# A change to a kernel

A Trainium2 kernel in raw Bass. Each change is traced through the code before it is run; then its result is given, and at the end why.

## The inputs

The reference program's inputs, by name, type and shape:

~~~text
x: float32 [16, 64, 512]
ctx_1024: float32 [16, 1601, 512]
mask_1x1xSxS2_ik0: int32 [1, 1, 64, 1601]
L0_xattn_w_q: float32 [512, 512]
L0_xattn_w_k: float32 [512, 512]
L0_xattn_w_v: float32 [512, 512]
L0_xattn_w_o: float32 [512, 512]
L0_attn_w_qkv: float32 [512, 1536]
L0_attn_b_qkv: float32 [1536]
L0_attn_a_q: float32 [32, 16]
L0_attn_b_q: float32 [16, 32]
L0_attn_a_v: float32 [32, 16]
L0_attn_b_v: float32 [16, 32]
L0_attn_w_proj: float32 [512, 512]
L0_attn_b_proj: float32 [512]
L0_ffn_wg1: float32 [512, 128]
L0_ffn_bg1: float32 [128]
L0_ffn_wg2: float32 [128, 40]
L0_ffn_bg2: float32 [40]
L0_ffn_We: float32 [20, 512, 512]
L0_ffn_be: float32 [20, 512]
~~~

## The kernel

This version passes the check below. Parts that the changes do not touch are left out, as marked.

~~~python
import concourse.bass as bass
from concourse import mybir
from contextlib import ExitStack
class Tally:
    def __init__(self, sem):
        self.sem, self.n = sem, 0
    def on(self, ins):
        self.n += 1
        ins.then_inc(self.sem, 1)
        return ins
def perceiver(nc, t, out):
    f32, f32r, i32, u32 = mybir.dt.float32, mybir.dt.float32r, mybir.dt.int32, mybir.dt.uint32
    ALU, ACT, AX = mybir.AluOpType, mybir.ActivationFunctionType, mybir.AxisListType
    NB, D, T, CW, PW, NC_, E, X8 = 16, 512, 1024, 416, 96, 4, 20, 15
    EPS = 1e-5
    SCALE = 32.0 ** -0.5
    R, X, EARLY, SPLIT, RW = 8, 6, 4, 9, D + 4
    LAST = E + X8
    root = ExitStack()
    with root:
        def sem(name):
            return root.enter_context(nc.semaphore(name))
        def sb(name, shape, dt=f32, es=root):
            return es.enter_context(nc.sbuf_tensor(name, shape, dt))
# ... lines 25 to 31 stand in the diff
        mv = sb("mv", [128, 8, 2])
        rstd = sb("rstd", [128, 8])
        ident = cst[:, 0:128]
# ... lines 35 to 39 left out
        raw = sb("raw", [128, 2, 4, D])
        wh = [[sb(f"wh0{j}", [128, 4, D], f32r) for j in range(2)]]
        mbd = sb("mbd", [128, 2, 128])
        lasting = ExitStack()
        wk = [sb(f"wk{j}", [128, 4, D], f32r, lasting) for j in range(2)]
# ... lines 45 to 69 left out
        xn = sb("xn", [128, 2, D], f32, first)
        first.close()
        second = ExitStack()
        pp = sb("pp", [128, 8 * D + PW], f32, second)
# ... lines 74 to 78 left out
        xu = [sb(f"xu{j}", [128, 4, T], f32r) for j in range(2)]
        wh.append([sb(f"wh1{j}", [128, 4, D], f32r) for j in range(2)])
        bro = sb("bro", [128, D + 4 * 4 + 40])
        g1 = [sb(f"g1{j}", [128, 4, 128], f32r) for j in range(2)]
        gw = sb("gw", [128, 24])
        nbias = sb("nbias", [128, 8])
        bproj, bcol, bg2 = bro[:, 0:D], bro[:, D:D + 16], bro[:, D + 16:D + 36]
        mid = ExitStack()
        kT = sb("kT", [128, 4, T], f32, mid)
        wh.append([sb(f"wh2{j}", [128, 4, D], f32r, mid) for j in range(2)])
        v2 = sb("v2", [128, 8, D], f32, mid)
# ... lines 90 to 98 stand in the diff
        be = sb("be", [E, D])
        hT = sb("hT", [128, T])
        pr = sb("pr", [128, 8, E])
# ... lines 102 to 108 left out
        sel = mbd[:, :, :].rearrange("p j n -> p (j n)")[:, 0:8 * E].rearrange("p (i e) -> p i e", e=E)
# ... lines 110 to 120 left out
        cs2 = sb("cs2", [128, 676])
        wr = sb("wr", [128, 6, 4, D])
        xi = sb("xi", [128, 6, RW])
# ... lines 124 to 130 stand in the diff
        xo = [xflat[1][:, j * 1024:(j + 1) * 1024].rearrange("p (h k n) -> p h k n", h=2, k=4) for j in range(2)]
        wraws = [raw[:, r] for r in range(2)] + [wr[:, r] for r in range(6)]
        wsplit = [[v[:, :, :] for v in wh[1]], [v[:, :, :] for v in wh[0]],
                  [xflat[0][:, j * 2048:(j + 1) * 2048].rearrange("p (k n) -> p k n", k=4) for j in range(2)]]
        upper, ones = cs2[:, 0:128], cs2[:, 128:256]
        tri, ks, e128, esh, jg = cs2[0:E, 256:296], cs2[0:E, 300:307], cs2[:, 320:340], cs2[:, 340:360], \
            cs2[0:1, 360:660]
        place_of = cs2[:, 660:676].bitcast(u32).rearrange("p (c i) -> p c i", c=2)
# ... lines 139 to 146 stand in the diff
        S = {n: sem(n) for n in names}
        d_we = [sem(f"d_we{i}") for i in range(R)]
        d_xi = [sem(f"d_xi{i}") for i in range(X)]
# ... lines 150 to 152 left out
        d_raw = (S["d_raw0"], S["d_raw1"])
# ... lines 154 to 159 left out
        def turn4(pe, bank, of, n=128):
# ... lines 161 to 163 left out
        def kview(bank):
            return bank[:, :].rearrange("p (k n) -> p k n", k=4)
# ... lines 166 to 178 left out
        uses = [("q", m) for m in range(4)] + [("k", g) for g in range(4)] + [("q", 4 + m) for m in range(4)]
# ... lines 180 to 203 left out
        def tensor(pe):
# ... lines 205 to 283 left out
            def spread(n):
                pe.wait_ge(S["v_o"], n)
                for p8 in range(8):
                    half, j = divmod(p8, 4)
# ... lines 288 to 371 left out
            def weight_lora(j, k):
# ... lines 373 to 375 left out
                last.then_inc(S["p_wl"], 1)
# ... lines 377 to 381 left out
            def project(i, w, bank):
                for k in range(4):
                    last = mm3(pe, bank[:, :], [v[:, k, i * 128:(i + 1) * 128] for v in xu],
                               [v[:, k, :] for v in w], k == 0, k == 3)
                return last
            def out_tile(i):
                if i % 2:
                    pe.wait_ge(S["g_h"], i // 2 - 1)
                else:
                    pe.wait_ge(S["v_h"], EARLY + i // 2 - 1)
                pe.wait_ge(*before("o", i))
                project(i, wh[0], pb[bank_of("o", i)]).then_inc(S["p_o"], 1)
            def turn_norm(i):
                pe.wait_ge(S["a_nx"], i + 1)
                if i >= 2:
                    pe.wait_ge(S["v_n2"], i - 1)
                elif i == 1:
                    pe.wait_ge(S["v_wl"], 1)
                turn4(pe, pb[3 + i % 2], lambda k: xall[:, i, k * 128:(k + 1) * 128]).then_inc(S["p_n"], 1)
            def queries2(hf, m):
                pe.wait_ge(S["v_n2"], 4 * hf + 4)
                pe.wait_ge(S["v_wl"], 4)
                pe.wait_ge(*before("qd", 4 * hf + m))
                feature_major(m, hf, wh[1], pb[bank_of("qd", 4 * hf + m)]).then_inc(S["p_qd"], 1)
            def keys2(hf, m):
                pe.wait_ge(S["v_w2"], 1)
                pe.wait_ge(*before("kT", 4 * hf + m))
                feature_major(m, hf, wh[2], pb[bank_of("kT", 4 * hf + m)]).then_inc(S["p_kT"], 1)
# ... lines 410 to 416 stand in the diff
                weight_lora(0, k)
            pe.wait_ge(S["s_bar"], BARRIER)
            out_tile(4)
            out_tile(5)
            turn_norm(0)
# ... lines 422 to 432 stand in the diff
            turn_norm(3)
            out_tile(7)
            for m in range(4):
                queries2(0, m)
# ... lines 437 to 460 stand in the diff
                            for j in range(4):
                                r, n, g = slice(32 * j, 32 * j + 32), 64 * (2 * i + b2), 2 * half + c
                                last = pe.matmul(scores2[64 * c:64 * c + 64, j, 2 * half + b2, :], q2[r, g, n:n + 64],
                                                 kT[r, g, n:n + 64], start=True, stop=True)
                last.then_inc(S["p_sc"], 1)
            def a_turn(i):
                for h in range(2):
                    pe.wait_ge(S["g_p2"], 2 * i + h + 1)
                    if i:
                        pe.wait_ge(S["a_t2"], 2 * i - 1 + h)
                    for j in range(4):
                        last = pe.transpose(pb[2 + h][:, j * 128:(j + 1) * 128],
                                            p2[i % 2][:, 4 * h + j].rearrange("p b k -> p (b k)"), ident)
# ... lines 474 to 501 stand in the diff
                    pe.wait_ge(S["a_nx"], 8 + i + 1)
                    pe.wait_ge(*before("n2", i))
                    turn4(pe, pb[bank_of("n2", i)], lambda k: xrow[:, i, k * 128:(k + 1) * 128]).then_inc(S["p_n2"], 1)
                else:
                    pe.wait_ge(S["v_g1"], 1)
                    pe.wait_ge(S["v_n2"], 8 + 4 * i + 4)
                    pe.wait_ge(*before("g1", i))
                    for k in range(4):
                        last = mm3(pe, pb[bank_of("g1", i)][:, :], [w[:, k, :] for w in g1],
                                   [v[:, k, i * 512:(i + 1) * 512] for v in xu], k == 0, k == 3)
                    last.then_inc(S["p_g1"], 1)
            for step in range(STEPS):
# ... lines 514 to 577 left out
            for j in range(X8):
                guards.append(pe.If(more > j))
                guards[-1].__enter__()
# ... lines 581 to 605 stand in the diff
            n = place.index(((what, i), bank[what, i]))
            for use, b in reversed(place[:n]):
                if b == bank[what, i]:
                    return read(*use)
            return S["s_bar"], BARRIER
        def last_of(b):
            return read(*[use for use, at in place if at == b][-1])
        def we_split(eng, n):
            eng.wait_ge(S["a_we"], n + 1)
            if n in (0, 2):
                eng.wait_ge(S["g_we"], n // 2 + 1)
            else:
                eng.wait_ge(S["v_we"], 1 if n == 1 else n - 1)
        def scalar(act):
            def copy(dst, src):
                return act.activation(dst, src, ACT.Copy)
            def weight_hi(dst, src, arrived):
                act.wait_ge(*arrived)
                copy(dst[0][:, :, :], src).then_inc(S["a_w"], 1)
            def turn_x(i):
# ... lines 626 to 628 left out
                copy(xt[0][:, :, (i % 4) * 128:(i % 4 + 1) * 128], kview(pb[5 + i % 2])).then_inc(S["a_xt"], 1)
            def context(n):
# ... lines 631 to 635 left out
                copy(chi[:, :, columns(n)], craw[:, :, :]).then_inc(S["a_ctx"], 1)
            def k_part(n, g):
# ... lines 638 to 640 left out
                copy(kk[:, g, :], at("k", 4 * n + g)[:, 0:CW]).then_inc(S["a_k"], 1)
            def queries(hf):
                for m in range(4):
                    act.wait_ge(S["p_q"], 4 * hf + m + 1)
                    copy(qc[:, m, hf * 512:(hf + 1) * 512], at("q", 4 * hf + m)[:, :]).then_inc(S["a_q"], 1)
# ... lines 646 to 648 left out
            def redo():
                act.drain().then_inc(S["s_redo"], 1)
                for i in range(EARLY):
                    act.wait_ge(S["s_redo"], REDONE + 4 * i)
                    early_hi(i).then_inc(S["s_redo"], 1)
            def cross(seg):
                for n in range(16 * seg, 16 * seg + NB + 1):
# ... lines 656 to 676 left out
                    def value(j):
# ... lines 678 to 684 left out
                        copy(vv[:, j % 4, :], at("v", j)[:, :]).then_inc(S["a_v"], 1)
                    for g in range(4):
                        if g % 2 == 0:
                            value(made(n) + g // 2)
                        for p8 in (2 * g, 2 * g + 1):
                            b = n - 16 * seg
                            bias = nmn[:, s, p8:p8 + 1] if seg else nm[:, b, p8:p8 + 1]
# ... lines 692 to 701 left out
                    if not seg and 0 <= n - SPLIT < EARLY:
                        act.wait_ge(S["v_o"], 2 * (n - SPLIT) + 2)
                        early_hi(n - SPLIT).then_inc(S["a_h"], 1)
# ... lines 705 to 722 left out
            for seg in range(1, NC_):
                guards.append(act.If(count > seg))
# ... lines 725 to 729 left out
                guards.pop().__exit__(None, None, None)
            act.drain().then_inc(S["s_bar"], 1)
# ... lines 732 to 740 stand in the diff
                act.activation(q2[:, m, hf * 512:(hf + 1) * 512], pb[bank_of("qd", 4 * hf + m)][:, :], ACT.Identity,
                               bias=bl[:, m:m + 1]).then_inc(S["a_qd"], 1)
            def keys2(hf, m):
                act.wait_ge(S["p_kT"], 4 * hf + m + 1)
                act.activation(kT[:, m, hf * 512:(hf + 1) * 512], pb[bank_of("kT", 4 * hf + m)][:, :], ACT.Identity,
                               bias=bcol[:, 4 + m:5 + m]).then_inc(S["a_kT"], 1)
            def first_hi(i):
                dst = xu[0][:, :, i * 128:(i + 1) * 128].rearrange("p c (b q) -> p c b q", b=2)
# ... lines 749 to 757 stand in the diff
                act.activation(dst, x_sb[:, i, :], ACT.Identity, bias=nbias[:, i:i + 1],
                               scale=rstd[:, i:i + 1]).then_inc(S["a_nx"], 1)
            def norm_hi(i):
                act.wait_ge(S["p_n"], i + 1)
                copy(xu[0][:, :, i * 128:(i + 1) * 128], kview(pb[3 + i % 2])).then_inc(S["a_n"], 1)
            for i in range(EARLY, 8):
# ... lines 764 to 766 left out
            norm(0, 0, xall[:, 0, :])
            norm(1, 1, xall[:, 1, :])
            weight_lora(0, 2)
# ... lines 770 to 775 stand in the diff
            norm(5, 5, xall[:, 5, :])
            norm_hi(2)
            norm_hi(3)
            norm(6, 6, xall[:, 6, :])
            norm(7, 7, xall[:, 7, :])
            queries2(0, 0)
# ... lines 782 to 803 stand in the diff
                    act.wait_ge(S["p_g1"], 2)
                else:
                    act.wait_ge(S["p_y"], n - 2)
                copy(wsplit[n % 3][0], wraws[n % R]).then_inc(S["a_we"] if n < E else S["a_wx"], 1)
            def gelu(hf):
                act.wait_ge(S["d_g1"], 32)
                act.wait_ge(S["p_g1"], hf + 1)
# ... lines 811 to 859 stand in the diff
            for h in range(2):
                act.wait_ge(S[f"d_s0{h}"], 64)
                copy(xrow[:, 4 * h:4 * h + 4, D:D + 1], mg[:, 4 * h:4 * h + 4, 1:2])
                act.activation(xrow[:, 4 * h:4 * h + 4, D + 1:D + 2].bitcast(u32),
                               place_of[:, 1, 4 * h:4 * h + 4].unsqueeze(2), ACT.Copy).then_inc(S["a_mk"], 1)
            def turn_tokens(n):
# ... lines 866 to 872 left out
                copy(xo[0][:, n % 2], kview(pb[5 + n % 2])).then_inc(S["a_xo"], 1)
            def block_of(n):
# ... lines 875 to 887 left out
                act.activation(yo[n % 4], pb[3 + n % 2][:, :], ACT.Identity,
                               scale=xi[:, n % X, D:D + 1]).then_inc(S["a_y"], 1)
# ... lines 890 to 900 left out
        def vector(dve):
            own = Tally(S["v_own"])
            def rest(dst, src, hi):
                return dve.tensor_tensor(dst, src, hi.bitcast(f32), ALU.subtract)
            def weight_lo(dst, src, n):
                dve.wait_ge(S["a_w"], n)
                rest(dst[1][:, :, :], src, dst[0][:, :, :]).then_inc(S["v_w"], 1)
# ... lines 908 to 911 left out
            def variance(i, n):
                dve.wait_ge(own.sem, own.n)
                dve.tensor_scalar(rstd[:, i:i + n], mv[:, i:i + n, 1], EPS, None, ALU.add).then_inc(S["v_var"], 1)
            def norm(i, dst):
                return dve.tensor_scalar(dst, x_sb[:, i, :], mv[:, i, 0:1], rstd[:, i:i + 1], ALU.subtract, ALU.mult)
# ... lines 917 to 953 left out
            def turn_x(i):
                dve.wait_ge(S["a_xt"], i + 1)
                pv, c = kview(pb[5 + i % 2]), slice((i % 4) * 128, (i % 4 + 1) * 128)
# ... lines 957 to 1020 left out
            def cross(seg):
# ... lines 1022 to 1024 left out
                for n in range(16 * seg, 16 * seg + NB + 1):
# ... lines 1026 to 1054 left out
                    for p8 in range(8):
                        if p8 == 4 and b + 1 < NB:
                            context(n + 1)
                            if not seg and 0 <= n - 1 - SPLIT < EARLY:
                                dve.wait_ge(S["a_h"], n - SPLIT)
                                early_lo(n - 1 - SPLIT).then_inc(S["v_h"], 1)
# ... lines 1061 to 1070 left out
                        if p8 % 2 and seg:
                            c = slice(p8 - 1, p8 + 1)
                            dve.wait_ge(S["v_max"], 8 * n + p8 + 1)
                            dve.tensor_tensor(cor[:, s, c], nmn[:, s, c], nm[:, b, c],
                                              ALU.subtract).then_inc(S["v_cor"], 1)
# ... lines 1076 to 1104 left out
            for j in range(2):
                dve.tensor_tensor(mbd[:, j, :], mbd[:, j, :], ident, ALU.add).then_inc(S["v_lora"], 1)
# ... lines 1107 to 1129 left out
            def stat(i):
# ... lines 1131 to 1134 left out
                own.on(dve.tensor_scalar(rstd[:, i:i + 1], mv[:, i:i + 1, 1], EPS, None, ALU.add))
                dve.tensor_scalar(nbias[:, i:i + 1], mv[:, i:i + 1, 0], -1.0, None, ALU.mult).then_inc(S["v_r"], 1)
            def first_lo(i):
                dve.wait_ge(S["a_h"], i + 1)
                hi, lo = [v[:, :, i * 128:(i + 1) * 128].rearrange("p c (b q) -> p c b q", b=2) for v in xu]
# ... lines 1140 to 1146 stand in the diff
                dve.tensor_scalar(q2[:, m, hf * 512:(hf + 1) * 512], pb[bank_of("qd", 4 * hf + m)][:, :],
                                  bl[:, m:m + 1], None, ALU.add).then_inc(S["v_qd"], 1)
            def norm_lo(i):
                dve.wait_ge(S["a_n"], i + 1)
                c = slice(i * 128, (i + 1) * 128)
                rest(xu[1][:, :, c], kview(pb[3 + i % 2]), xu[0][:, :, c]).then_inc(S["v_n2"], 1)
# ... lines 1153 to 1162 stand in the diff
                dve.wait_ge(S["v_x1"], i + 1)
                stat(i)
# ... lines 1165 to 1174 left out
            out_add(4)
            out_add(5)
# ... lines 1177 to 1201 stand in the diff
                own.on(dve.tensor_reduce(mx2[:, s, :].rearrange("p (j t) -> p j t", j=4), scores2, AX.X, ALU.max))
                dve.wait_ge(own.sem, own.n)
                if i >= 2:
                    dve.wait_ge(S["p_t2"], 2 * (i - 2) + 2)
                mx = mx2[:, s, :].rearrange("p (j h b) -> p j h b", j=4, h=2)
                for h in range(2):
# ... lines 1208 to 1222 stand in the diff
                    own.on(dve.tensor_reduce(ls2[:, i % 3, :], p2[i % 2].rearrange("p t b k -> p (t b) k"), AX.X,
# ... lines 1224 to 1231 stand in the diff
                                      ALU.add).then_inc(S["v_x2"], 1)
                    dve.wait_ge(S["v_x2"], i + 1)
# ... lines 1234 to 1249 stand in the diff
            def we_lo(n):
                dve.wait_ge(S["a_we"] if n < E else S["a_wx"], n + 1 if n < E else n - E + 1)
                dve.tensor_tensor(wsplit[n % 3][1], wraws[n % R], wsplit[n % 3][0].bitcast(f32),
                                  ALU.subtract).then_inc(S["v_we"] if n < E else S["v_wx"], 1)
            we_lo(1)
            def chain(ins):
                own.on(ins)
# ... lines 1257 to 1260 left out
            chain(dve.tensor_tensor(pr[:, :, :], lg, bg2.unsqueeze(1).to_broadcast(wide), ALU.add))
            chain(dve.tensor_reduce(sg[:, :], pr[:, :, :], AX.X, ALU.max))
            dve.tensor_tensor(pr[:, :, :], pr[:, :, :], sg[:, :].unsqueeze(2).to_broadcast(wide),
                              ALU.subtract).then_inc(S["v_lg"], 1)
# ... lines 1265 to 1282 left out
            dve.tensor_tensor(sel[:, :, :], m12[:, 0, :, :], m12[:, 1, :, :], ALU.add).then_inc(S["v_sel"], 1)
            dve.wait_ge(S["v_sel"], 1)
            dve.tensor_reduce(pre[:, 8, :], sel[:, :, :].rearrange("p i e -> p e i"), AX.X,
                              ALU.add).then_inc(S["v_pre"], 1)
            dve.memset(pre[:, 0, :], 0.0)
            own.on(dve.tensor_copy(pre[:, 1, :], sel[:, 0, :]))
            for i in range(1, 7):
                dve.wait_ge(own.sem, own.n)
                ins = dve.tensor_tensor(pre[:, i + 1, :], pre[:, i, :], sel[:, i, :], ALU.add)
                if i < 6:
                    own.on(ins)
                else:
                    ins.then_inc(S["v_pre"], 1)
# ... lines 1296 to 1299 left out
            dve.tensor_scalar(orep[:, :], ones[0:E, :], sm[0:E, 9:10], None, ALU.mult).then_inc(S["v_orep"], 1)
# ... lines 1301 to 1322 left out
            dve.tensor_tensor(gt[:, :, :], gt[:, :, :], pr[:, :, :], ALU.mult).then_inc(S["v_gt"], 1)
# ... lines 1324 to 1355 left out
            for n, i in enumerate(BY_DVE):
                dve.wait_ge(d_ga[i], 16)
                for c in range(2):
                    if c:
                        dve.wait_ge(S["v_out"], 2 * n + 1)
                    dve.tensor_tensor(x_sb[:, i, :], x_sb[:, i, :], yga[:, i, c, :], ALU.add).then_inc(S["v_out"], 1)
        BY_DVE, BY_POOL = (0, 2, 3, 5, 7), (1, 4, 6)
        def gpsimd(pool):
# ... lines 1364 to 1374 left out
            def redo():
                pool.drain().then_inc(S["s_redo"], 1)
            def cross(seg):
                for n in range(16 * seg, 16 * seg + NB):
                    for p8 in range(8):
                        pool.wait_ge(S["v_rl"], 4 * n + p8 // 2 + 1)
                        pool.tensor_scalar(frame(p8), frame(p8), rl[:, n % 2, p8:p8 + 1], None,
                                           ALU.mult).then_inc(S["g_pn"], 1)
# ... lines 1383 to 1401 left out
            def first_lo(i):
                pool.wait_ge(S["a_h"], i + 1)
                hi, lo = [v[:, :, i * 128:(i + 1) * 128].rearrange("p c (b q) -> p c b q", b=2) for v in xu]
                pool.tensor_tensor(lo, acct[:, 2 * i:2 * i + 2, :].rearrange("p b (c q) -> p c b q", c=4),
                                   hi.bitcast(f32), ALU.subtract).then_inc(S["g_h"], 1)
            own = Tally(S["g_ln"])
            def factors(n, i):
                pool.wait_ge(S["v_r"], n + 1)
                alone(pool.tensor_tensor(rstd[:, i:i + 1], rstd[:, i:i + 1], cst[:, 140:141], ALU.pow))
                pool.tensor_tensor(nbias[:, i:i + 1], nbias[:, i:i + 1], rstd[:, i:i + 1],
                                   ALU.mult).then_inc(S["g_r"], 1)
            first_lo(5)
            factors(0, 0)
            factors(1, 1)
            first_lo(7)
            for i in range(2, 8):
                factors(i, i)
            pool.wait_ge(S["d_par"], 32)
            for i in range(8):
# ... lines 1421 to 1438 stand in the diff
                        ins = pool.tensor_tensor(wsplit[0][1][:, k, :], wraws[0][:, k, :],
                                                 wsplit[0][0][:, k, :].bitcast(f32), ALU.subtract)
                    if i == 7:
                        ins.then_inc(S["g_we"], 1)
            pool.wait_ge(S["a_we"], 3)
            pool.wait_ge(d_we[2], 16)
            pool.tensor_tensor(wsplit[2][1], wraws[2], wsplit[2][0].bitcast(f32), ALU.subtract).then_inc(S["g_we"], 1)
# ... lines 1446 to 1472 left out
            for n, i in enumerate(BY_POOL):
                pool.wait_ge(d_ga[i], 16)
                for c in range(2):
                    if c:
                        pool.wait_ge(S["g_out"], 2 * n + 1)
                    pool.tensor_tensor(x_sb[:, i, :], x_sb[:, i, :], yga[:, i, c, :], ALU.add).then_inc(S["g_out"], 1)
        cleared = [(7 * j, 7) for j in range(5)]
        Z_ALL = 16 * (4 * len(cleared) + 1)
        def sync(sp):
# ... lines 1482 to 1486 left out
            sp.dma_start(raw[:, 0], t["wq"]).then_inc(d_raw[0], 16)
            sp.dma_start(x_sb[:, 4:8, :], xv[4:8].rearrange("i p d -> p i d")).then_inc(d_x[1], 16)
            sp.dma_start(raw[:, 1], t["wk"]).then_inc(d_raw[1], 16)
# ... lines 1490 to 1507 left out
            def cross(seg, chunk):
                if seg == 1:
                    sp.wait_ge(S["p_o"], EARLY)
# ... lines 1511 to 1513 left out
                for b in range(NB - 1):
                    context(16 * seg + b + 1, b + 1, chunk)
                    if seg == 0 and b == 2:
                        sp.wait_ge(S["g_zero"], 1)
                        for first_, n_ in cleared:
                            for k in range(4):
                                sp.dma_start(t["xg"][first_ * 128:(first_ + n_) * 128,
                                                     k * 128:(k + 1) * 128].rearrange("(a p) n -> p a n", p=128),
                                             zero[:, :].unsqueeze(1).to_broadcast([128, n_, 128])).then_inc(
                                    S["d_z"], 16)
                        sp.dma_start(t["xg"][:, D:RW], t["empty"]).then_inc(S["d_z"], 16)
                    if seg == 0 and b == 4:
                        sp.wait_ge(S["v_w"], 3)
                        sp.dma_start(raw[:, 0], t["wo"]).then_inc(d_raw[0], 16)
                    if seg == 0 and b == 5:
                        sp.dma_start(raw[:, 1], t["w2q"]).then_inc(d_raw[1], 16)
                    if seg == 0 and b == 7:
                        sp.wait_ge(S["v_w"], 4)
                        sp.dma_start(raw[:, 0], t["w2k"]).then_inc(d_raw[0], 16)
# ... lines 1533 to 1536 left out
            sp.dma_start(raw[:, 0], t["wv"]).then_inc(d_raw[0], 16)
# ... lines 1538 to 1545 left out
            while guards:
                if len(guards) == 1:
                    sp.drain().then_inc(S["s_redo"], 1)
                    sp.wait_ge(S["s_redo"], BARRIER)
                    sp.dma_start(x_sb[:, 0:EARLY, :], xv[0:EARLY].rearrange("i p d -> p i d")).then_inc(S["s_redo"], 16)
# ... lines 1551 to 1555 left out
            sp.wait_ge(S["p_wl"], 4)
            sp.dma_start(raw[:, 1], t["w2v"]).then_inc(d_raw[1], 16)
            sp.wait_ge(S["v_w2"], 1)
            sp.dma_start(raw[:, 0], t["wproj"]).then_inc(d_raw[0], 16)
            def load_weight(n):
                if n >= LAST:
                    return
                r = n % R
# ... lines 1564 to 1572 stand in the diff
                    sp.dma_start(wraws[r], t["We"][n]).then_inc(d_we[r], 16)
                else:
                    expert = sp.value_load(ji[0:1, n - E:n - E + 1], min_val=0, max_val=E - 1)
                    sp.dma_start(wraws[r], t["We"][bass.ds(expert, 1)].rearrange(
                        "a p k n -> (a p) k n")).then_inc(d_we[r], 16)
            sp.wait_ge(S["p_n"], 8)
# ... lines 1579 to 1585 stand in the diff
                load_weight(n)
            load_weight(R + 1)
# ... lines 1588 to 1645 left out
def kernel(**inputs):
# ... lines 1647 to 1651 left out
    NC, CW, K = 4, 416, 1601
# ... lines 1653 to 1726 left out
~~~

## The check

Each version is built for the chip and then run in the instruction-level simulator with its race detector on. The run must end, and the outputs must be finite and agree with the reference within bounds. A version can fail by a data race, a semaphore race, a deadlock, NaN or inf, wrong values, a read of memory that it has not written, or a refusal by the build. The simulator fills memory that was never written with NaN and refuses most reads of bytes that still belong to an earlier tile. The race detector takes semaphore waits and drains, with what follows from them, as order. Queue order serves between TensorE's matmuls and transposes, except in the row-tile case below; on another engine it does not order a compute instruction's write after an earlier compute instruction's read, whatever the distance. It also counts as data races, when nothing orders them, two engines on one PSUM bank and 32-partition quadrant, reads included; two matmuls from different row tiles of one tiling mode into one bank and quadrant; and two Pool instructions in which different Q7 cores both read or both write the same 16 partitions, the cores being counted from each operand's start partition. A wait on an engine's compute instruction covers its earlier compute instructions. Most reads of SBUF or PSUM bytes last written under another tensor's name are refused, padding included.

## Change 1, to the kernel above

~~~diff
--- before.py
+++ after.py
@@ -25,7 +25,8 @@
         banks = root.enter_context(nc.psum_tensor("bank", [128, 8, 512], f32))
         pb = [banks[:, i, :] for i in range(8)]
         scores, turned = banks[:, 4:8, 0:CW], banks[:, 4:8, CW:CW + 64]
-        scores2, turned2 = banks[:, 4:8, 0:256].rearrange("p j (t k) -> p j t k", t=4), banks[:, 4:6, 256:512]
+        scores2, turned2 = banks[:, 4:8, 0:256].rearrange("p j (t k) -> p j t k", t=4), banks[:, 4:8, 256:384].rearrange(
+            "p (h b) (c q) -> p b h c q", b=2, c=2)
         cst = sb("cst", [128, 384])
         x_sb = sb("x_sb", [128, 8, D])
         stats = sb("stats", [128, 8, 6])
@@ -90,9 +91,10 @@
         q2 = sb("q2", [128, 4, T], f32, mid)
         p2b = sb("p2b", [128, 8, 2, 64], f32, mid)
         pt2 = raw[:, 1].rearrange("p k n -> p (k n)").rearrange("p (s t q) -> p s t q", s=2, t=8)
-        bl = sb("bl", [128, 4], f32, mid)
+        bl = sb("bl", [128, 8], f32, mid)
         mx2 = sb("mx2", [128, 2, 16], f32, mid)
         ls2 = sb("ls2", [128, 3, 16], f32, mid)
+        wh.append([sb(f"wh3{j}", [128, 4, D], f32r, mid) for j in range(2)])
         mid.close()
         xm = sb("xm", [128, 2, D])
         hx = xm[:, :, :].rearrange("p j n -> p (j n)")
@@ -124,7 +126,7 @@
         xall = acc[:, 0:8 * D].rearrange("p (i n) -> p i n", i=8)
         xrow = acc[:, 0:8 * RW].rearrange("p (i n) -> p i n", i=8)
         p2 = [xall[:, 6:8, :].rearrange("p i n -> p (i n)").rearrange("p (t b k) -> p t b k", t=8, b=2), p2b[:, :, :, :]]
-        bvr, g1raw = xall[:, 4, :], xall[:, 5, :].rearrange("p (k n) -> p k n", k=4)
+        g1raw = xall[:, 5, :].rearrange("p (k n) -> p k n", k=4)
         yo = [xm[:, 0, :], xm[:, 1, :], hT[:, 0:D], hT[:, D:T]]
         yga = wr[:, 0:4].rearrange("p r (a c) n -> p (r a) c n", c=2)
         xflat = [v[:, :, :].rearrange("p k n -> p (k n)") for v in xu]
@@ -139,8 +141,8 @@
         names = """d_cst d_x0 d_x1 d_ctx d_cap d_z d_raw0 d_raw1 d_par
             v_own p_ids v_ids g_rstd v_mv v_var v_xn p_xt a_xt v_xt a_w v_w p_q a_q g_own g_zero
             a_ctx v_ctx p_k a_k v_k p_v a_v p_s v_max a_exp p_t a_pt v_pt p_pv v_o v_cap v_cor a_cor v_rl g_pn v_dg p_dg  v_lora s_bar
-            a_h v_h g_h p_o v_x1 s_redo v_r g_r g_ln a_nx p_n a_n v_n2 p_wl a_wl v_wl p_bl v_bl a_bv p_qd a_qd v_qd
-            p_kT a_kT p_v2 v_v2 a_w2 v_w2 g_we g_xb p_sc v_sm a_e2 v_rl2 g_p2 p_t2 a_t2 p_a2 a_h2 v_h2 p_pj v_x2 p_n2 a_n2
+            a_h v_h g_h p_o v_x1 s_redo v_r g_r g_ln a_nx p_n a_n v_n2 p_wl a_wl v_wl p_bl v_bl p_qd a_qd v_qd
+            p_kT a_kT p_v2 a_v2 a_w2 v_w2 g_we g_xb p_sc v_sm a_e2 v_rl2 g_p2 p_t2 a_t2 p_a2 a_h2 v_h2 p_pj v_x2 p_n2 a_n2
             d_g1 d_gate a_g1 v_g1 p_g1 a_gelu p_lg v_lg a_le v_sel v_pre p_cnt v_orep v_slot v_ji
             v_gt p_gT v_gT p_be v_y d_s00 d_s01 d_s1 a_mk g_out a_we v_we a_wx v_wx p_xo a_xo v_xo p_y a_y v_out d_out
             """.split()
@@ -410,7 +412,7 @@
             def values2(i):
                 pe.wait_ge(S["v_wl"], 8)
                 pe.wait_ge(*before("v2", i))
-                project(i, wh[1], pb[bank_of("v2", i)]).then_inc(S["p_v2"], 1)
+                project(i, wh[3], pb[bank_of("v2", i)]).then_inc(S["p_v2"], 1)
             pe.wait_ge(S["v_o"], NB)
             pe.wait_ge(d_raw[1], 32)
             for k in range(4):
@@ -422,11 +424,9 @@
             turn_norm(1)
             pe.wait_ge(S["d_par"], 32)
             pe.wait_ge(S["v_wl"], 4)
-            for c in range(4):
-                pe.matmul(pb[6][:, c:c + 1], mbd[:, 0, :], bcol[:, c:c + 1], start=True, stop=True)
-            for c in range(4):
-                last = pe.matmul(pb[7][:, c * 128:(c + 1) * 128], bcol[:, 8 + c:9 + c].to_broadcast([128, 128]),
-                                 mbd[:, 1, :], start=True, stop=True)
+            for c in range(8):
+                last = pe.matmul(pb[6][:, c:c + 1], mbd[:, c // 4, :], bcol[:, c + c // 4 * 4:c + c // 4 * 4 + 1],
+                                 start=True, stop=True)
             last.then_inc(S["p_bl"], 1)
             out_tile(6)
             turn_norm(2)
@@ -437,24 +437,20 @@
                 if m < 2:
                     turn_norm(4 + 2 * m)
                     turn_norm(5 + 2 * m)
-            for m in range(4):
-                queries2(1, m)
             pe.wait_ge(d_raw[1], 48)
             for m in range(4):
                 pe.wait_ge(*before("wl", 4 + m))
                 weight_lora(1, m)
                 keys2(0, m)
-            for i in range(4):
-                values2(i)
             def a_scores(i):
                 if i:
                     pe.wait_ge(S["v_sm"], 2 * i)
                 if i % 4 == 0:
-                    pe.wait_ge(S["a_qd"], 4)
-                    pe.wait_ge(S["v_qd"], 4)
+                    pe.wait_ge(S["a_qd"], 6 if i else 2)
+                    pe.wait_ge(S["v_qd"], 2)
                     pe.wait_ge(S["a_kT"], i + 4)
                 if i >= 3:
-                    pe.wait_ge(S["v_h2"], 2 * (i - 3) + 2)
+                    pe.wait_ge(S["v_h2"], i - 2)
                 for half in range(2):
                     for b2 in range(2):
                         for c in range(2):
@@ -474,28 +470,29 @@
                     last.then_inc(S["p_t2"], 1)
             def a_values(i):
                 pe.wait_ge(S["a_t2"], 2 * i + 2)
-                pe.wait_ge(S["v_v2"], i + 1)
+                pe.wait_ge(S["a_v2"], i + 1)
                 pe.wait_ge(S["v_sm"], 2 * min(i + 2, 7) + 2)
                 if i:
-                    pe.wait_ge(S["v_h2"], 2 * (i - 1) + 2)
+                    pe.wait_ge(S["v_h2"], i)
                 for g in range(4):
                     for j in range(4):
                         half, c = divmod(g, 2)
                         for b2 in range(2):
                             r = slice(64 * b2, 64 * b2 + 64)
-                            last = pe.matmul(turned2[32 * j:32 * j + 32, b2, 64 * g:64 * g + 64],
+                            last = pe.matmul(turned2[32 * j:32 * j + 32, b2, half, c],
                                              v2[r, i, 128 * g + 32 * j:128 * g + 32 * j + 32],
                                              pt2[r, i % 2, 4 * half + j, 64 * c:64 * c + 64], start=True, stop=True)
-                            if g == 3 and j == 3:
-                                last.then_inc(S["p_a2"], 1)
+                last.then_inc(S["p_a2"], 1)
             def dense(what, i):
-                if what == "kT":
+                if what == "qd":
+                    queries2(1, i - 4)
+                elif what == "kT":
                     keys2(1, i - 4)
                 elif what == "v2":
                     values2(i)
                 elif what == "pj":
                     pe.wait_ge(S["v_w2"], 2)
-                    pe.wait_ge(S["v_h2"], 2 * i + 2)
+                    pe.wait_ge(S["v_h2"], i + 1)
                     pe.wait_ge(*before("pj", i))
                     project(i, wh[0], pb[bank_of("pj", i)]).then_inc(S["p_pj"], 1)
                 elif what == "n2":
@@ -581,25 +578,27 @@
                 block_of(E + j)
             while guards:
                 guards.pop().__exit__(None, None, None)
-        beside = [([("kT", 4)], [("kT", 5)], []), ([("kT", 6)], [("kT", 7)], []),
-                  ([("v2", 4)], [("v2", 5)], []), ([("v2", 6)], [("pj", 0)], []),
-                  ([("v2", 7)], [("pj", 1)], [("n2", 0)]), ([("pj", 2)], [], [("n2", 1)]),
-                  ([("pj", 3)], [], [("n2", 2)]), ([("pj", 4)], [], [("n2", 3)]),
-                  ([("pj", 5)], [("g1", 0)], [("n2", 4)]), ([("pj", 6)], [], [("n2", 5)]),
-                  ([("pj", 7)], [], [("n2", 6)]), ([], [], [("n2", 7)]), ([], [], [("g1", 1)])]
+        beside = [([("qd", 4)], [("qd", 5)], [("qd", 6)]), ([("qd", 7)], [("kT", 4)], []),
+                  ([("kT", 5)], [("v2", 0)], [("kT", 6)]), ([("kT", 7)], [("v2", 1)], [("v2", 2)]),
+                  ([("v2", 3)], [("pj", 0)], []), ([("v2", 4)], [("pj", 1)], []),
+                  ([("v2", 5)], [("pj", 2)], [("n2", 0)]), ([("v2", 6)], [("pj", 3)], [("n2", 1)]),
+                  ([("v2", 7)], [("pj", 4)], [("n2", 2)]), ([("pj", 5)], [], [("n2", 3)]),
+                  ([("pj", 6)], [], [("n2", 4)]), ([("pj", 7)], [], [("g1", 0), ("n2", 5), ("n2", 6)]),
+                  ([], [], [("n2", 7)]), ([], [], [("g1", 1)])]
+        step_of = {use: step for step, parts in enumerate(beside) for part in parts for use in part}
         STEPS = len(beside)
-        ring = [("o", i) for i in range(EARLY, 8)] + [("qd", m) for m in range(8)]
-        ring += [use for m in range(4) for use in (("wl", 4 + m), ("kT", m))] + [("v2", i) for i in range(4)]
+        ring = [("o", i) for i in range(EARLY, 8)] + [("qd", m) for m in range(4)]
+        ring += [use for m in range(4) for use in (("wl", 4 + m), ("kT", m))]
         place = [(("wl", k), 4 + k) for k in range(4)] + [(use, n % 3) for n, use in enumerate(ring)]
         place += [(use, n % 2) for n, use in enumerate([use for step in beside for part in step for use in part])]
         bank = dict(place)
-        done = {"wl": ("v_wl", 0), "o": ("v_x1", 0), "kT": ("a_kT", 0), "v2": ("v_v2", 0),
+        done = {"wl": ("v_wl", 0), "o": ("v_x1", 0), "kT": ("a_kT", 0), "v2": ("a_v2", 0),
                 "pj": ("v_x2", 0), "n2": ("v_n2", 8), "g1": ("a_gelu", 0)}
         def bank_of(what, i):
             return bank[what, i]
         def read(what, i):
             if what == "qd":
-                return S["v_qd" if i % 2 else "a_qd"], i // 2 + 1
+                return (S["a_qd"], i - 1) if i >= 4 else (S["v_qd" if i % 2 else "a_qd"], i // 2 + 1)
             name, base = done[what]
             return S[name], base + i + 1
         def before(what, i):
@@ -732,9 +731,7 @@
             act.wait_ge(S["s_bar"], BARRIER)
             def weight_lora(j, k):
                 act.wait_ge(S["p_wl"], 4 * j + k + 1)
-                if j:
-                    act.wait_ge(S["p_qd"], 8)
-                copy(wh[1][0][:, k, :], pb[bank_of("wl", 4 * j + k)][:, :]).then_inc(S["a_wl"], 1)
+                copy(wh[1 + 2 * j][0][:, k, :], pb[bank_of("wl", 4 * j + k)][:, :]).then_inc(S["a_wl"], 1)
             def queries2(hf, m):
                 act.wait_ge(S["p_qd"], 4 * hf + m + 1)
                 act.wait_ge(S["v_bl"], 1)
@@ -749,9 +746,7 @@
                 copy(dst, acct[:, 2 * i:2 * i + 2, :].rearrange("p b (c q) -> p c b q", c=4)).then_inc(S["a_h"], 1)
             def norm(n, i, dst):
                 act.wait_ge(S["g_r"], n + 1)
-                if n == 11:
-                    act.wait_ge(S["v_v2"], 8)
-                elif n == 12:
+                if n == 12:
                     act.wait_ge(S["v_g1"], 1)
                 elif n >= 13:
                     act.wait_ge(S["p_t2"], 14)
@@ -770,6 +765,8 @@
             weight_lora(0, 3)
             norm(2, 2, xall[:, 2, :])
             norm(3, 3, xall[:, 3, :])
+            act.wait_ge(d_raw[0], 64)
+            copy(wh[2][0][:, :, :], raw[:, 0]).then_inc(S["a_w2"], 1)
             norm(4, 4, xall[:, 4, :])
             norm_hi(0)
             norm_hi(1)
@@ -782,22 +779,19 @@
             for i in range(4, 8):
                 norm_hi(i)
             queries2(0, 2)
-            act.wait_ge(S["p_n"], 5)
-            act.wait_ge(S["p_bl"], 1)
-            copy(bvr, pb[7][:, :]).then_inc(S["a_bv"], 1)
-            act.wait_ge(d_raw[0], 64)
-            copy(wh[2][0][:, :, :], raw[:, 0]).then_inc(S["a_w2"], 1)
-            for m in (0, 2):
-                queries2(1, m)
             for m in range(4):
+                if m == 2:
+                    act.wait_ge(d_raw[0], 80)
+                    copy(wh[0][0][:, :, :], raw[:, 0]).then_inc(S["a_w2"], 1)
                 weight_lora(1, m)
                 keys2(0, m)
-            act.wait_ge(d_raw[0], 80)
-            copy(wh[0][0][:, :, :], raw[:, 0]).then_inc(S["a_w2"], 1)
+            def values2(i):
+                act.wait_ge(S["p_v2"], i + 1)
+                copy(v2[:, i, :], pb[bank_of("v2", i)][:, :]).then_inc(S["a_v2"], 1)
             def we_hi(n):
                 act.wait_ge(d_we[n % R], 16 * (n // R + 1))
                 if n == 0:
-                    act.wait_ge(S["p_v2"], 8)
+                    act.wait_ge(S["p_qd"], 8)
                 elif n == 1:
                     act.wait_ge(S["p_pj"], 8)
                 elif n == 2:
@@ -811,49 +805,59 @@
                 act.wait_ge(S["p_sc"], 8)
                 act.activation(hx[:, hf * 512:(hf + 1) * 512], pb[bank_of("g1", hf)][:, :], ACT.Gelu,
                                bias=gw[:, 20:21]).then_inc(S["a_gelu"], 1)
+            def beside_read(uses):
+                for what, i in uses:
+                    if what == "qd":
+                        queries2(1, i - 4)
+                    elif what == "kT":
+                        keys2(1, i - 4)
+                    elif what == "v2":
+                        values2(i)
+                    elif what == "n2":
+                        act.wait_ge(S["p_n2"], i + 1)
+                        copy(xu[0][:, :, i * 128:(i + 1) * 128], kview(pb[bank_of("n2", i)])).then_inc(S["a_n2"], 1)
+                    elif what == "g1":
+                        gelu(i)
+            def norms(step):
+                for i in range(8):
+                    if step_of["pj", i] == step:
+                        norm(8 + i, i, xrow[:, i, 0:D])
             for step in range(STEPS):
-                if step < 2:
-                    keys2(1, 2 * step)
-                if 0 <= step - 4 < 8:
-                    norm(8 + step - 4, step - 4, xrow[:, step - 4, 0:D])
                 if step < 8:
                     i = step
                     pv = p2[i % 2].rearrange("p t b k -> p (t b k)")
                     act.wait_ge(S["v_sm"], 2 * i + 2)
                     act.activation(pv, pv, ACT.Exp, scale=SCALE).then_inc(S["a_e2"], 1)
+                beside_read(beside[step][0])
                 if 0 <= step - 1 < 8:
                     i = step - 1
                     for h in range(2):
                         act.wait_ge(S["p_t2"], 2 * i + h + 1)
                         if i >= 2:
-                            act.wait_ge(S["p_a2"], 2 * (i - 2) + 2)
+                            act.wait_ge(S["p_a2"], i - 1)
                         else:
                             act.wait_ge(S["p_wl"], 8)
                         copy(pt2[:, i % 2, 4 * h:4 * h + 4, :].rearrange("p a c -> p (a c)"),
                              pb[2 + h][:, :]).then_inc(S["a_t2"], 1)
-                if step < 2:
-                    keys2(1, 2 * step + 1)
+                norms(step - 1)
+                beside_read(beside[step][1])
                 if 0 <= step - 2 < 8:
                     i = step - 2
-                    for b2 in range(2):
-                        c = slice(i * 128 + 64 * b2, i * 128 + 64 * b2 + 64)
-                        act.wait_ge(S["p_a2"], 2 * i + b2 + 1)
-                        copy(xu[0][:, :, c],
-                             turned2[:, b2, :].rearrange("p (g q) -> p g q", g=4)).then_inc(S["a_h2"], 1)
-                if 0 <= step - 4 < 8:
-                    i = step - 4
-                    act.wait_ge(S["p_n2"], i + 1)
-                    copy(xu[0][:, :, i * 128:(i + 1) * 128], kview(pb[bank_of("n2", i)])).then_inc(S["a_n2"], 1)
+                    c = slice(i * 128, i * 128 + 128)
+                    act.wait_ge(S["p_a2"], i + 1)
+                    for g in range(4):
+                        ins = act.activation(xu[0][:, g, c].rearrange("p (b q) -> p b q", b=2), turned2[:, :, g // 2, g % 2],
+                                             ACT.Identity, bias=bl[:, 4 + g:5 + g])
+                        if g % 2:
+                            ins.then_inc(S["a_h2"], 1)
+                beside_read(beside[step][2])
                 if step == 3:
                     act.wait_ge(S["d_g1"], 32)
                     copy(g1[0][:, :, :], g1raw).then_inc(S["a_g1"], 1)
                 if step == 5:
                     we_hi(0)
-                if step == 8:
-                    gelu(0)
-                if step == 11:
+                if step == 12:
                     we_hi(1)
-            gelu(1)
             act.wait_ge(S["v_lg"], 1)
             act.activation(pr[:, :, :], pr[:, :, :], ACT.Exp).then_inc(S["a_le"], 1)
             we_hi(2)
@@ -1140,7 +1144,8 @@
                 rest(lo, acct[:, 2 * i:2 * i + 2, :].rearrange("p b (c q) -> p c b q", c=4), hi).then_inc(S["v_h"], 1)
             def weight_lora(j, k):
                 dve.wait_ge(S["a_wl"], 4 * j + k + 1)
-                rest(wh[1][1][:, k, :], pb[bank_of("wl", 4 * j + k)][:, :], wh[1][0][:, k, :]).then_inc(S["v_wl"], 1)
+                w = wh[1 + 2 * j]
+                rest(w[1][:, k, :], pb[bank_of("wl", 4 * j + k)][:, :], w[0][:, k, :]).then_inc(S["v_wl"], 1)
             def queries2(hf, m):
                 dve.wait_ge(S["p_qd"], 4 * hf + m + 1)
                 dve.wait_ge(S["v_bl"], 1)
@@ -1153,10 +1158,6 @@
             def weight2(j, n):
                 dve.wait_ge(S["a_w2"], n)
                 rest(wh[j][1][:, :, :], raw[:, 0], wh[j][0][:, :, :]).then_inc(S["v_w2"], 1)
-            def values2(i):
-                dve.wait_ge(S["a_bv"], 1)
-                dve.wait_ge(S["p_v2"], i + 1)
-                dve.tensor_tensor(v2[:, i, :], pb[bank_of("v2", i)][:, :], bvr, ALU.add).then_inc(S["v_v2"], 1)
             def out_add(i):
                 dve.wait_ge(S["p_o"], i + 1)
                 dve.tensor_tensor(x_sb[:, i, :], x_sb[:, i, :], pb[bank_of("o", i)][:, :], ALU.add).then_inc(S["v_x1"], 1)
@@ -1177,25 +1178,22 @@
             norm_lo(0)
             norm_lo(1)
             dve.wait_ge(S["p_bl"], 1)
-            dve.tensor_copy(bl[:, :], pb[6][:, 0:4]).then_inc(S["v_bl"], 1)
+            dve.tensor_copy(bl[:, :], pb[6][:, 0:8]).then_inc(S["v_bl"], 1)
             out_add(6)
             norm_lo(2)
             norm_lo(3)
             out_add(7)
+            weight2(2, 1)
             norm_lo(4)
             norm_lo(5)
             queries2(0, 1)
             norm_lo(6)
             norm_lo(7)
             queries2(0, 3)
-            weight2(2, 1)
-            for m in (1, 3):
-                queries2(1, m)
             for k in range(4):
                 weight_lora(1, k)
-            for i in range(4):
-                values2(i)
-            weight2(0, 2)
+                if k == 2:
+                    weight2(0, 2)
             def a_softmax(i):
                 s = i % 2
                 dve.wait_ge(S["p_sc"], i + 1)
@@ -1208,15 +1206,16 @@
                     dve.tensor_tensor(p2[s][:, 4 * h:4 * h + 4, :, :], scores2[:, :, 2 * h:2 * h + 2, :],
                                       mx[:, :, h, :].unsqueeze(3).to_broadcast([128, 4, 2, 64]),
                                       ALU.subtract).then_inc(S["v_sm"], 1)
+            def norm2_lo(uses):
+                for what, i in uses:
+                    if what == "n2":
+                        c = slice(i * 128, (i + 1) * 128)
+                        dve.wait_ge(S["a_n2"], i + 1)
+                        rest(xu[1][:, :, c], kview(pb[bank_of("n2", i)]), xu[0][:, :, c]).then_inc(S["v_n2"], 1)
             for step in range(STEPS):
                 if step < 8:
-                    a_softmax(step)
-                for part in beside[step]:
-                    for what, i in part:
-                        if what == "v2":
-                            values2(i)
-                if step < 8:
                     i = step
+                    a_softmax(i)
                     dve.wait_ge(S["a_e2"], i + 1)
                     if i >= 3:
                         dve.wait_ge(S["g_p2"], 2 * (i - 3) + 2)
@@ -1224,8 +1223,9 @@
                                              ALU.add))
                     dve.wait_ge(own.sem, own.n)
                     dve.reciprocal(ls2[:, i % 3, :], ls2[:, i % 3, :]).then_inc(S["v_rl2"], 1)
-                if 0 <= step - 3 < 8:
-                    i = step - 3
+                for i in range(8):
+                    if step_of["pj", i] != step:
+                        continue
                     dve.wait_ge(S["g_xb"], i + 1)
                     dve.wait_ge(S["p_pj"], i + 1)
                     dve.tensor_tensor(x_sb[:, i, :], x_sb[:, i, :], pb[bank_of("pj", i)][:, :],
@@ -1234,16 +1234,15 @@
                     stat(i)
                 if 0 <= step - 2 < 8:
                     i = step - 2
-                    for b2 in range(2):
-                        c = slice(i * 128 + 64 * b2, i * 128 + 64 * b2 + 64)
-                        dve.wait_ge(S["a_h2"], 2 * i + b2 + 1)
-                        rest(xu[1][:, :, c], turned2[:, b2, :].rearrange("p (g q) -> p g q", g=4),
-                             xu[0][:, :, c]).then_inc(S["v_h2"], 1)
-                if 0 <= step - 4 < 8:
-                    i = step - 4
-                    c = slice(i * 128, (i + 1) * 128)
-                    dve.wait_ge(S["a_n2"], i + 1)
-                    rest(xu[1][:, :, c], kview(pb[bank_of("n2", i)]), xu[0][:, :, c]).then_inc(S["v_n2"], 1)
+                    c = slice(i * 128, i * 128 + 128)
+                    for g in range(4):
+                        dve.wait_ge(S["a_h2"], 2 * i + g // 2 + 1)
+                        ins = dve.scalar_tensor_tensor(
+                            out=xu[1][:, g, c].rearrange("p (b q) -> p b q", b=2), in0=turned2[:, :, g // 2, g % 2],
+                            scalar=bl[:, 4 + g:5 + g], in1=xu[0][:, g, c].rearrange("p (b q) -> p b q", b=2).bitcast(f32),
+                            op0=ALU.add, op1=ALU.subtract)
+                    ins.then_inc(S["v_h2"], 1)
+                norm2_lo(beside[step][2])
                 if step == 3:
                     dve.wait_ge(S["a_g1"], 1)
                     rest(g1[1][:, :, :], g1raw, g1[0][:, :, :]).then_inc(S["v_g1"], 1)
@@ -1421,18 +1420,17 @@
                 pool.wait_ge(S["a_nx"], i + 1)
                 pool.tensor_tensor(x_sb[:, i, :], x_sb[:, i, :], bproj, ALU.add).then_inc(S["g_xb"], 1)
                 pool.wait_ge(S["g_xb"], i + 1)
-            for i in range(STEPS - 2):
-                if i >= 8:
-                    factors(8 + i - 3, i - 3)
-                    continue
-                pool.wait_ge(S["v_rl2"], i + 1)
-                for h in range(2):
-                    pv = p2[i % 2][:, 4 * h:4 * h + 4].rearrange("p t b k -> p (t b) k")
-                    pool.tensor_tensor(pv, pv, ls2[:, i % 3, 8 * h:8 * h + 8].unsqueeze(2).to_broadcast([128, 8, 64]),
-                                       ALU.mult).then_inc(S["g_p2"], 1)
-                if i >= 3:
-                    factors(8 + i - 3, i - 3)
-                if i >= 6:
+            for i in range(STEPS):
+                if i < 8:
+                    pool.wait_ge(S["v_rl2"], i + 1)
+                    for h in range(2):
+                        pv = p2[i % 2][:, 4 * h:4 * h + 4].rearrange("p t b k -> p (t b) k")
+                        pool.tensor_tensor(pv, pv, ls2[:, i % 3, 8 * h:8 * h + 8].unsqueeze(2).to_broadcast([128, 8, 64]),
+                                           ALU.mult).then_inc(S["g_p2"], 1)
+                for j in range(8):
+                    if step_of["pj", j] == i:
+                        factors(8 + j, j)
+                if i in (6, 7):
                     pool.wait_ge(S["a_we"], 1)
                     pool.wait_ge(d_we[0], 16)
                     for k in (2 * (i - 6), 2 * (i - 6) + 1):
@@ -1564,9 +1562,9 @@
                 if n == 0:
                     sp.wait_ge(S["v_w2"], 2)
                 elif n == 1:
-                    sp.wait_ge(S["p_a2"], 16)
+                    sp.wait_ge(S["p_a2"], 8)
                 elif n < R:
-                    sp.wait_ge(S["p_a2"], 16)
+                    sp.wait_ge(S["p_a2"], 8)
                 else:
                     we_split(sp, n - R) if n - R < E else sp.wait_ge(S["v_wx"], n - R - E + 1)
                 if n < E:
@@ -1579,7 +1577,7 @@
             sp.dma_start(g1raw, t["wg1"]).then_inc(S["d_g1"], 16)
             load_weight(0)
             load_weight(1)
-            sp.wait_ge(S["p_a2"], 16)
+            sp.wait_ge(S["p_a2"], 8)
             sp.dma_start(be[:, :], t["be"]).then_inc(S["d_gate"], 16)
             sp.dma_start(cs2[:, :], t["cs2"]).then_inc(S["d_gate"], 16)
             for n in range(2, R + 1):
~~~

### Trace

1. The hunks in order.
 - `turned2` becomes banks 4..7, columns 256:384, viewed (p, b, h, c, q), with h = bank pair.
 - `bl` grows to 8 columns; `wh3` is added in `mid`.
 - `bvr` and `a_bv`, `v_v2` go; `a_v2` comes.
 - PE: `values2` uses `wh[3]`; the bias matmul makes 8 columns in bank 6; `queries2(1,m)` and the first `values2` move into steps; `p_a2` counts one per i.
 - `beside`, `ring`, `done`, `read` change.
 - ACT: `weight_lora`, `w2k` split, `values2`, steps, `a_h2` (2 per i).
 - DVE: same split, `v_h2` one per i.
 - Pool: `factors` by `step_of`. SP: `p_a2` 8.

2. `turned2` shape. `banks[:, 4:8, 256:384]` is [128,4,128]. The pattern string is "p (h b) (c q) -> p b h c q" with b=2, c=2: bank 4+2h+b, column 256+64c+q. `turned2[32j.., b2, half, c]` is 32 partitions by 64 columns in bank 4+2*half+b2. `a_values` uses lhsT rows `64*b2`, so row tile b2 writes banks of parity b2 only. Two row tiles never meet in one bank, which the PSUM page of the Trainium skill requires. Lhs [64,32], rhs [64,64], output [32,64]: legal. Four j give four quadrants.

3. Do `a_scores` collide with it? `scores2[64c.., j, ...]` sits in banks 4..7, columns 0:256, row tile j, output half c. Scores row tile j writes bank 4+j; values row tile b2 writes banks of that parity. Score tiles are 32-row and value tiles 64-row, so the check's rule on two row tiles "of one tiling mode" does not join them. Between the two: `a_values(i)` waits `v_sm >= 2*min(i+2,7)+2`, so scores(i+2) have been read by DVE and hence finished. Scores(i) wait `v_h2 >= i-2` for i>=3: i=3 needs 1, the reads of values(0). Step order on PE is left out, but values(i) wait for scores(i+2), and scores(i+3) wait `v_h2 >= i+1`, so they follow values(i), and that wait makes values(i) complete. Order holds.

4. PSUM bank conflicts among ACT, DVE and PE in banks 4..7. ACT reads turned2 for step i after `p_a2 >= i+1`. DVE reads turned2 for g after `a_h2 >= 2i + g//2 + 1`. ACT increments on g=1 and g=3. DVE g=0 reads banks 4,5 (h=0) after ACT's g=0,1; ACT g=2,3 read banks 6,7. DVE g=2 waits for 2i+2. Disjoint. Does DVE's next `a_softmax` touch banks while ACT reads? DVE a_softmax(step+1) needs `p_sc >= step+2`, and follows its own `v_h2` work in queue, which waited on `a_h2`. At step s, DVE runs a_softmax(s) before values(s-2) reads; ACT reads turned2(s-2) after `p_a2 >= s-1`, and values(s-2) waited `v_sm >= 2*min(s,7)+2`, i.e. softmax(s) done. So ACT comes after softmax(s). Scores(s+1) need `v_h2 >= s-1`, hence after values(s-2) reads. The ordering is complete. For s=8, i=6: min gives 7. Closed.

5. `v_h2` is one per i on g=3; a wait covers earlier ones. `a_values(i)` waits `v_h2 >= i`. `pj(i)` waits i+1. ACT reads `xu` writes in the block of i: does `xu` still hold norm values used by qd and kT? qd4..7 (hf=1) read `xu` columns 512:1024, and kT likewise? `queries2(0)` reads `xu` columns 0:512 and finished in the prologue; hf=1 reads columns 512..1023. ACT writes `xu` columns i*128 at step i+2; columns 512 start at i=4, step 6. But `values2(i)` uses `wh[3]` with `xu`: `project(i, ...)` reads `xu[:, k, i*128:...]`. v2 is thus read from normalised x at column block i, as is kT. The attention output h(i) overwrites block i at step i+2.

6. So is v2(i) finished before ACT writes block i? `a_values(i)` waits `a_v2 >= i+1`, and ACT's h(i) write waits `p_a2 >= i+1`, so v2(i) matmuls are done. kT hf=0 finished earlier: `a_kT >= 4` before scores(0). kT hf=1 reads columns 512+, scores(4) wait `a_kT >= 8`, before values(4). qd hf=1 likewise `a_qd >= 6`: hf=0 gives 2 on ACT, hf=1 gives 4, all on ACT. `read` for i>=4 returns (a_qd, i-1): i=4 gives 3. Right. `a_scores(4)` waiting a_qd 6 and a_kT 8; `v_qd` 2. Good.

7. DVE's xu[1] write is after the same chain via `a_h2`. Good.

8. Softmax per key subset: is n index batch 64? kT and q2 for batches 2i+b2; scores(i) for i<4 use n<512. Correct.

9. Bias of v. Formerly bvr added to v2; now `bl[:,4+g]` is added after attention. Softmax rows sum to one, since `g_p2` multiplies by 1/l before the transpose. Output feature for partition 32j+r, chunk g is 128g+32j+r: the feature-major bias column g, partition p. The matmul: `mbd[:, c//4, :]`, column `c + c//4*4`: c=4 gives 8, c=7 gives 11. Formerly out = bcol(8+c) broadcast as lhsT with mbd[:,1,:] as rhs: out[m,n] = sum_p bcol[p] mbd[p,n]. Now out[n,0] = sum_p mbd[p,n]·bcol[p]. Same value. Only bank 6 columns 0:8. Each `start=True` clears bits only, data remain.

10. Bank 6 use: DVE copies `pb[6][:,0:8]` after `p_bl`. The wl uses (0,k) take banks 4..7, read earlier; PE waits `v_wl >= 4` before it. Bank 6 next meets scores(0) in the steps; scores(0) wait a_qd >= 2, and ACT queries2(0,0) waits `v_bl`. Ordered. `bl` lies in `mid`, and ACT reads with `v_bl` waited earlier in its queue; DVE reads its own `bl` after `v_bl` in queries2. Good.

11. The ring banks. Prologue ring: 4 o, 4 qd, then 8 wl/kT alternating: 16 uses mod 3. Place 0-2; steps use n%2 in banks 0,1. `before` finds the previous use of that bank. a_turn(0) waits `g_p2` 1; that chain goes DVE rl2(0) ← softmax(0) after DVE weight_lora(1,3) in its queue, and DVE read it last after `a_wl`. ACT's read preceded via `a_wl`. Closed. Bank 3: norms turn 3+i%2, read by norm_lo earlier in DVE. Fine.

12. Step list banks, flattened order: qd4:0, qd5:1, qd6:0, qd7:1, kT4:0, kT5:1, v2_0:0, kT6:1, kT7:0, v2_1:1, v2_2:0, v2_3:1, pj0:0, v2_4:1, pj1:0, v2_5:1, pj2:0, n2_0:1, v2_6:0, pj3:1, n2_1:0, v2_7:1, pj4:0, n2_2:1, pj5:0, n2_3:1, pj6:0, n2_4:1, pj7:0, g1_0:1, n2_5:0, n2_6:1, n2_7:0, g1_1:1. Waits follow `read`: n2 gives v_n2 8+i+1, g1 a_gelu. PE issues parts in this order presumably; the step loop is left out.

13. g1(0) at step 11 part 2: `v_n2 >= 8+4` covers n2_0..3, lists steps 6..9. Good; g1(1) needs 16. Its bank predecessor n2_6. ACT `gelu` writes `hx` over xm, waits `p_sc >= 8` as before. In ACT step 11, part 2 runs gelu(0), then n2_5, n2_6. DVE norm2_lo skips g1. PE for n2_5 (bank 0) waits pj7's `v_x2`; DVE does it in step 11. But does n2_5 need norm 13, which ACT does in step(pj5)+1 = 10? pj5 at step 9, norm at ACT step 10. n2_6: pj6 step 10, norm step 11 before part 2. n2_7: pj7 step 11, norm in step 12. n2_4 at step 10: pj4 step 8, norm step 9. n2_3 at step 9: pj3 step 7, norm 8. n2_0 step 6: pj0 step 4, norm 5. All precede.

14. `pj(i)` waits `v_h2 >= i+1`: pj0 at step 4 part 1; h(0) comes at DVE step 2. pj3 at step 7, h3 at step 5. pj4 step 8, h at 6; pj5 step 9, h 7; pj6 step 10, h 8; pj7 step 11, h 9. DVE at step s handles pj first and then h(s-2), so pj's h is earlier. No cycle.

15. v2(i) versus values: value(0) in PE at step 2 probably; v2_0 at step 2 part 1. ACT at step 2 reads part 1 before h(0). v2_2 at step 3 part 2, values(2) at step 4. v2_3 step 4 part 0, values(3) step 5. v2_7 step 8, values(7) step 9. Good. kT7 at step 3, scores(4) in PE at step 4 or one earlier: does PE issue scores(step+1) at step? The step loop is left out; `a_values(i)` at step i+2 waits `v_sm` of softmax(i+2) = step. If scores(4) were issued at the head of step 4 or late in step 3, both follow kT7 in step 3 part 0.

16. ACT/DVE deadlock: ACT step s waits `v_sm 2s+2`, then parts. PE part 0 for step 0 qd4 waits bank 0's last ring use kT3 (n=15, bank 0): `a_kT 4`. Fine. ACT step 2 part 1 v2_0 waits PE; PE v2 waits `v_wl >= 8`. Fine. kT6 at step 2 part 2 for bank 1 waits kT5's read, ACT part 0. Fine.

17. Norm at ACT step s writes `xrow[:, i, 0:D]` with RW=516, aliasing `xall` p2[0] in xall 6:8 (elements 3072..4095) and g1raw in xall 5 (2560..3071). xrow 4 covers 2064..2575: overlaps g1raw's first 16 elements. n=12 waits `v_g1`; ACT norm(12) at step 9, `v_g1` at DVE step 3. xrow 5 covers 2580..3091: overlaps p2[0]; n>=13 waits `p_t2 14`. i=6 turn is 2*6+2=14. Good. Does x_sb norm wait for `g_r`, issued by Pool at step_of pj. `factors(8+j,j)` waits `v_r`. Pool at step 6,7 waits `a_we`, ACT step 5 we_hi(0), waiting `p_qd >= 8`: wsplit[0] = wh[1], last read by qd7. Good; `load_weight(0)` into raw[:,0] after `v_w2 2`. `wh[0]` weight2(0,2) uses wproj; ACT split at m==2 waits d_raw 80; SP loads after `v_w2` 1, DVE early. wh[0] was read by out_tile(7): does ACT wait on `p_o`? ACT's write of wh[0][0] comes after weight_lora(1,1) with p_wl >= 6, issued by PE after all out tiles. Closed. wh[2] write by ACT now between norms: who last used those bytes? wh2 sits in `mid`, over earlier arena tensors; ACT passed the barrier. `kT`, `wh3` likewise.

18. `wh3` space: `mid` grows by 2×4×512×4 = 16 KiB per partition plus 16 bytes. After `mid.close()`, xm, be, hT, pr, cs2, wr (6×8 KiB), xi overlay. `wr` loads start after `p_a2 >= 8`; wh3's last read is v2_7 matmuls, before `p_a2` 8. Other overlays, `xm` `hx` by `gelu` after `p_sc 8`: xm may overlay `kT` at the start of `mid`, 16 KiB; xm 4 KiB lies in kT. kT's last reader is scores. Then be (2 KiB), hT (4 KiB), pr lie in kT too; cs2 etc. in wh2. Left-out tiles 102..120 are small. wr covers up to 48 KiB further. The mid total: 16+16+16+16+4+16 KiB is 84 KiB. Whether it exceeds the root depends on the sizes left out: the total cannot be formed exactly, though the known part is summed next.

19. Known root: cst 1.5, x_sb 16, raw 16, wh0 16, mbd 1, then wk etc. overlaid; xu 32, wh1 16, bro 2.2, g1 4, gw: about 105 KiB, plus mid 84 gives 189, plus stats and `acc` (above 16.1 KiB, perhaps as `acct`) gives about 206 if `acc` is separate. The usable amount is about 208 KiB by the SBUF page. The allocation of `acc` is left out, so this stays open; `acc` holds xall while kT and the rest of `mid` are live, hence it is apart from them.

20. `scalar_tensor_tensor` on DVE: in0 PSUM, in1 SBUF, scalar SBUF; one PSUM tensor, legal by the PSUM page. Identity with f32r output matches the copy. The subtraction (t+b)-hi equals lo.

21. `xu` block reuse by n2: ACT n2(i) writes xu block i after `p_n2`, but pj(i) read it: n2 needs norm after `v_x2`, after `p_pj`. Closed. `we_hi(1)` at step 12 waits `p_pj 8` and wsplit[1]=wh[0]. `wh[1]` DVE we_lo and Pool writes after ACT's `a_we`. Fine.

22. `pt2` is raw[:,1]: ACT waits `p_wl >= 8`. Fine; wraws[1] load waits `p_a2 8`. SP's g1raw load waits `p_n 8`, and bvr is gone, so xall 4 is free. Weighed: the riskiest new access is ACT's bias copy beside scores in banks 4..7, closed by `v_sm` min(i+2,7) and `v_h2 >= i-2`. The space sum is the residual doubt. The forecast is a pass.

Verdict before the run: it passes the check (chance of passing: 77 in 100).

### Result

The version failed with a data race.

~~~text
RaceCondition: Single-core race (core 0)
WRITE(wr) without proper synchronization with prior op READ(bl) which is DVE instruction #683, but this WRITE is only synchronized with DVE instructions through #676. The current op is SDMA packets on HWDGE queue of SP (qSPDynamicHW) engines 0,1,2,3,4,5,6,7,8,9,10,11,12,13,14,15 (#66 on engine 0).
Prior Instruction I-14573 : DVE TensorScalarPtr wait:S[a_h2]>=15 out=[dt.float32r@xu1_set+896:[[4096, 128], [1, 128]]] in=[dt.float32@bank_set+2304:[[4096, 128], [512, 2], [1, 64]], dt.float32@bl_set+4:[[8, 128], [1, 1]], dt.float32@xu0_set+896:[[4096, 128], [1, 128]]] op0=AluOpType.add reverse0=False op1=AluOpType.subtract reverse1=False apply_transpose=False is_tensor_scalar_addr=False is_scalar_tensor_tensor=True is_tensor_tensor_scan=False negate_second_output=False 
Current Instruction I-616 :  SP DMACopy wait:S[p_a2]>=8 out=[dt.float32@wr_set+10240:[[12288, 128], [1, 2048]]] in=[dt.float32@in_We_set+1835008:[[2048, 128], [1, 2048]]] queue=qSPDynamicHW mode=Copy oob_is_err=True cce_op=AluOpType.bypass single_packet=False ant_dge_precooked=True  update:S[d_we7]+=16
~~~

## Trying a fix

The write is `load_weight(7)`: offset 10240 is 5 x 2048, `wr[:, 5]`, and its wait is `p_a2` 8. The read is DVE's `scalar_tensor_tensor` for i=7, g=0: `xu1` offset 896, `bl` column 4, `a_h2` 15. `bl` lies in the closed `mid`, so this weight slot reuses its bytes. `p_a2` 8 says only that the value matmuls ended; ACT and then DVE read `bl` after that. The change moved the value bias into these reads, but left the load on the PE count; step 18 of the trace weighed `wh3` and missed `bl`. The load needs DVE's last read: `v_h2` 8, which follows `a_h2` 16, hence ACT's reads and `p_a2` 8. `raw[:, 1]` holds no `bl`; `be` and `cs2` are allocated before `wr`, hence below `bl`. Their waits stay.

~~~diff
--- before.py
+++ after.py
@@ -1565,5 +1565,5 @@
                     sp.wait_ge(S["p_a2"], 8)
                 elif n < R:
-                    sp.wait_ge(S["p_a2"], 8)
+                    sp.wait_ge(S["v_h2"], 8)
                 else:
                     we_split(sp, n - R) if n - R < E else sp.wait_ge(S["v_wx"], n - R - E + 1)
~~~

`v_h2` rises once per i, on g=3, so 8 covers all four reads for i=7 and, through `a_h2` 16, ACT's. No cycle shows: reaching `v_h2` 8 at step 9 needs weight load 0 and `g1raw`, both issued earlier, while load 1 is first used at step 12. Space is unchanged. The remaining risk is a later fault in the tail that this race hid, such as another overlay or the reordered dense steps; a pass is likely. Chance of passing: 83 in 100.

The patched version passed the check.

The run confirms the cause: with `v_h2` 8 the race is gone and no later fault shows in the check; the patched version was not run on a chip. The patch cures the fault. It orders more than the fault needs: loads 2 to 6 go to `wr[:, 0]` to `wr[:, 4]`, which do not hold `bl`, yet they now wait as long as load 7. The other `p_a2` waits, left as they were, passed.

## Why change 1 failed

The deciding rule is the check's: only semaphore waits, drains and what follows from them order SP's load after DVE's read, and a wait on TensorE's count says nothing of the reads that come after that count.

In the kernel before change 1, `bl` was last read by `queries2`, before the scores and hence before `p_a2`; the same wait then released its space safely.

On a chip the harm is possible too: the overview page of the Trainium skill likewise names only semaphores between the engines, though timing may hide it (not run).

The trace in hindsight. Step 10 stopped short: its true sentence "`bl` lies in `mid`, and ACT reads with `v_bl` waited earlier in its queue" checked who writes `bl` before its first read, and never its last read. Step 18 went wrong: it listed the tensors that overlay `mid` and closed `wh3` against `p_a2 >= 8` and `kT` by its last reader, the scores, but skipped `bl`. Step 9 had already found that `bl[:,4+g]` is added after attention, and step 4 that those reads follow `p_a2`; joined with SP's wait, which the change only renumbers from `p_a2` 16 to 8 for the same point, that gives the race. Step 22 named the bank sharing as the riskiest access and called the space sum the residual doubt.

Without the message, the exact slot of `wr` over `bl` needs the sizes of left-out tensors, but the open lifetime shows in print. Step 19's doubt over space is settled by the patched version, which keeps the same tensors. The recounts in steps 6 and 12 hold.

To carry over. When a change adds a later read of a tensor whose space is reused after a close, compare its new last reader with the wait that releases the space: here a wait on TensorE's semaphore did not cover the ACT and DVE reads that follow it.
